# A change to a kernel

A Trainium2 kernel in raw Bass for eight cores. Each change is traced through the code before it is run; then its result is given, and at the end why.

## The inputs

From the reference program:

~~~python
kernel_name = 'mk_recurrent_d1_jaxref_1024_f14e6c'
~~~

The reference program's inputs, by name, type and shape, before any split over the cores:

~~~text
L0_attn_x: float32 [4, 4096, 1024]
L0_attn_Wq: float32 [1024, 1024]
L0_attn_bq: float32 [1024]
L0_attn_Wk: float32 [1024, 1024]
L0_attn_bk: float32 [1024]
L0_attn_Wv: float32 [1024, 1024]
L0_attn_bv: float32 [1024]
L0_attn_Wo: float32 [1024, 1024]
L0_attn_norm_w: float32 [64]
L0_ffn_gate_w: float32 [8, 1024]
L0_ffn_gate_b: float32 [8]
L0_ffn_expert_w: float32 [8, 1024, 1024]
L0_ffn_expert_b: float32 [8, 1024]
~~~

## The kernel

This version passes the check below. Parts that the changes do not touch are left out, as marked.

~~~python
import numpy as np
import ml_dtypes
import concourse.bass as bass
import concourse.mybir as mybir
from concourse.bass_utils import run_bass_kernel_spmd
from contextlib import ExitStack
F32 = mybir.dt.float32
BF16 = mybir.dt.bfloat16
U32 = mybir.dt.uint32
AF = mybir.ActivationFunctionType
ALU = mybir.AluOpType
AX = mybir.AxisListType
BF = ml_dtypes.bfloat16
# ... lines 14 to 22 stand in the diff
def make_cfg(S=4096, D=1024, NH=16, NE=8):
    cfg = dict(S=S, D=D, NH=NH, DH=64, NE=NE)
    cfg["C2"] = NH // 2
    cfg["KI"] = D // 128
    cfg["RC"] = S // 128
# ... lines 28 to 33 left out
def build_program(cfg):
    nc = bass.Bass("TRN2", target_bir_lowering=False)
    S, D, KI, C2, RC = cfg["S"], cfg["D"], cfg["KI"], cfg["C2"], cfg["RC"]
    SO, RCO, NE, NQG = cfg["SO"], cfg["RCO"], cfg["NE"], cfg["NQG"]
    NG = S // 512
    NGO = SO // 512
    NTILE = (2 * SO + 127 * NE) // 128
    dt = nc.dram_tensor
    x_d = dt("x", [S, D], F32, kind="ExternalInput")
    wq_d = dt("wq", [C2, 128, D], F32, kind="ExternalInput")
    wk_d = dt("wk", [C2, 128, D], F32, kind="ExternalInput")
    wv_d = dt("wv", [2, 4, 128, KI * 128], F32, kind="ExternalInput")
    wo_d = dt("wo", [C2, 128, D], F32, kind="ExternalInput")
    we_d = dt("we", [2 * KI, 4, 128, NE * 128], F32, kind="ExternalInput")
# ... lines 48 to 50 left out
    bqT_d = dt("bqT", [128, C2], F32, kind="ExternalInput")
    bkT_d = dt("bkT", [128, C2], F32, kind="ExternalInput")
# ... lines 53 to 61 left out
    s0_d = dt("slots0", [NTILE * 128, 2], U32, kind="ExternalInput")
    qsp_d = dt("qsp", [C2, 128, SO], BF16)
    kv_d = dt("kvsp", [NQG, C2, 128, 4, 512], BF16)
    zsp_d = dt("zsp", [C2, 128, SO], BF16)
    xn_d = dt("xnrows", [SO + 128, D], BF16)
    slot_d = dt("slots", [NTILE * 128, 2], U32)
    y_d = dt("yslots", [NTILE * 128, D], F32)
    out_d = dt("out", [SO, D], F32, kind="ExternalOutput")
    tiles = []
    for g in range(NG):
        tiles += [(g, "K", q) for q in range(4)]
        if g < NGO:
            tiles += [(g, "Q", q) for q in range(4)]
        tiles += [(g, "V", r) for r in range(4)]
    NT = len(tiles)
    n_kq = np.cumsum([t[1] != "V" for t in tiles])
    n_q = np.cumsum([t[1] == "Q" for t in tiles])
    n_v = np.cumsum([t[1] == "V" for t in tiles])
# ... lines 80 to 93 stand in the diff
            shapes.append((n, kn, j // 4 * 2048 + par * 512 + j % 4 * 128,
                           max(0, 128 * p), p >= 0 and par == 0))
# ... lines 96 to 115 stand in the diff
        if k + 1 < NTILE:
            chunks.append(("T", k + 1, 0))
        chunks.append(("H", k, 1))
    NLAST = len(chunks)
    chunks += [("B", rc, half) for rc in range(ROWS_IN) for half in range(2)]
    NBIAS = len(chunks)
    for rc in range(ROWS_IN):
        chunks += [("O", rc, 0), ("O", rc, 1)]
# ... lines 124 to 127 left out
    chunk_no = {ch: c for c, ch in enumerate(chunks)}
    pieces = []
    for c in range(NCH):
        if chunks[c][0] == "B":
            pieces.append((c, 0, 1, True))
        elif chunks[c][0] == "T":
            pieces.append((c, 0, KI, True))
# ... lines 135 to 137 left out
    stage = [(p[0] >= NLAST) + (p[0] >= NBIAS) for p in pieces]
    windows = [(CH_FROM, CH_TO), (B_FROM, B_TO), (O_FROM, O_TO)]
    def plan():
# ... lines 141 to 159 left out
        at = [([], []) for _ in range(NB + LAG // 2)]
# ... lines 161 to 206 left out
        for b in range(NB + LAG // 2):
# ... lines 208 to 236 left out
            if 2 * b >= LAG:
# ... lines 238 to 245 left out
                if b in z_of:
                    by_a = max(act, pe + 0.33) + 0.60
                    by_v = max(dve, pe + 0.33) + 0.69
                    z_end[z_of[b]] = min(by_a, by_v) + 0.1
                    if by_a < by_v:
                        act, z_who[z_of[b]] = by_a, "A"
                    else:
                        dve, z_who[z_of[b]] = by_v, "V"
                fill(b, 1, sorted(free_at(j) for j in range(7))[1])
        assert done == NP
        return (who, slot, z_who, chunk_who, at, held, ch_bank,
# ... lines 257 to 262 left out
    group_of = {c: b for b in range(len(chunk_at))
                for half in chunk_at[b] for c in half}
    assert len(group_of) == NCH
    z_at = {n: b for b, n in z_of.items()}
    first_y = group_of[NLAST - 1] + 1
    NZ = (NQG - 1) * C2
    assert first_y < z_at[NZ] and group_of[NLAST] >= first_y
    silu_at = {}
    for rc in range(ROWS_IN):
        silu_at.setdefault(group_of[chunk_no[("O", rc, 0)]], []).append(rc + 2)
    for rc in range(2):
# ... lines 274 to 279 stand in the diff
                              len(chunk_at) - 1), []).append(rc)
    n_act = np.cumsum([s[5] != "V" for s in steps])
    n_cpy = np.cumsum([0 if s[5] != "V" else 1 + (s[4] and s[3] < 384)
# ... lines 283 to 285 left out
    ended = [c for at in chunk_at for half in at for c in half]
    ch_no = {c: 1 + sum(ch_who[d] == ch_who[c] for d in ended[:i])
             for i, c in enumerate(ended)}
    es = ExitStack()
    sem = lambda name: es.enter_context(nc.semaphore(name))
    with es:
# ... lines 292 to 294 left out
        we = [sbt(f"we{j}", NE * 512, BF16) for j in range(2 * KI)]
        sb2 = sbt("sb2", 33824, BF16)
# ... lines 297 to 301 left out
        st_rs = sbt("st_rs", RC, F32)
        st_nb = sbt("st_nb", RC, F32)
        bqT = sbt("bqT", C2, F32)
        bkT = sbt("bkT", C2, F32)
# ... lines 306 to 326 left out
        wk, wv, wq = we[0:2], we[2:4], we[4:6]
        xnT = [we[6][:, :], we[7][:, :]]
        xbuf = [f32(we[8 + i // 2], 2048 * (i % 2), 1024) for i in range(8)]
        rope = [f32(we[12 + i], 0, 2048) for i in range(2)]
        tb = [f32(we[14 + i], 0, 2048) for i in range(2)]
        xnbf = [sb2[:, 1024 * i:1024 * i + 1024] for i in range(4)]
        sqb = [sb2[:, 4096 + 1024 * i:5120 + 1024 * i] for i in range(3)]
        kst = [sb2[:, 7168 + 1024 * i:8192 + 1024 * i] for i in range(4)]
        vst = [sb2[:, a:a + 2048] for a in (29728, 11264, 31776)]
        vtmp = [f32(sb2, 13312 + 2048 * i, 1024) for i in range(2)]
        lnq = [f32(sb2, 17408 + 1024 * i, 512) for i in range(2)]
        rq = [f32(sb2, 19456 + 1024 * i, 512) for i in range(2)]
        bv_bc = f32(sb2, 21504, D)
        RE = RCO * NE
        L, W, O1, O2, PRE, POS = (
            f32(sb2, 23552 + 2 * RE * i, RE) for i in range(6))
        XE = f32(sb2, 25088, NTILE * NE)
        TE = f32(sb2, 25712, NE * 16)
        TB = f32(sb2, 25968, NE * NE)
        MK = mkp[:, RE - NE:2 * RE - NE]
        M1, M2, R1, R2, DD, EX, DN, P1, P2 = (
# ... lines 348 to 354 stand in the diff
        zst = [sb2[:, 26656 + 512 * i:27168 + 512 * i] for i in range(2)]
        xs = [sb2[:, 27680 + 1024 * i:28704 + 1024 * i] for i in range(2)]
        xsT = [sb2[:, 29728 + 1024 * i:30752 + 1024 * i] for i in range(2)]
        yst = [f32(sb2, 31776, 1024), f32(early, 0, 1024)]
        zero = f32(sb2, 27680, 1024)
        y1 = [f32(we[i // 2], 2048 * (i % 2), 1024) for i in range(12)] * 2
        woT = [we[6 + hp // 4][:, 1024 * (hp % 4):1024 * (hp % 4) + 1024]
               for hp in range(C2)]
        zall = [we[8 + w // 2][:, 2048 * (w % 2):2048 * (w % 2) + 2048]
                for w in range(C2)]
        yo = [f32(we[12 + i // 2], 2048 * (i % 2), 1024) for i in range(4)]
        xc = [f32(we[14 + i // 2], 2048 * (i % 2), 1024) for i in range(4)]
        xnr = [f32(sb2, 27680 + 2048 * i, 1024) for i in range(2)]
# ... lines 368 to 400 left out
        s_vb, s_vm = sem("v_biased"), sem("v_scaled")
        s_kst = [sem(f"kq_stored{i}") for i in range(4)]
# ... lines 403 to 409 left out
        s_kv = [sem(f"ld_kv{i}") for i in range(C2)]
        s_qT = [sem(f"ld_q{i}") for i in range(4)]
        s_sc, s_act, s_cpy, s_own, s_av = (
            sem(n) for n in ("scores", "act_sq", "dve_cp", "dve_sq", "av"))
        s_zc, s_pm = sem("z_copied"), sem("masked")
        s_zout = [sem(f"z_stored{i}") for i in range(2)]
        s_xg = [sem(f"ld_xs{i}") for i in range(2)]
        s_mt, s_mh = sem("xs_turned"), sem("half_tile")
        s_mb, s_mo = sem("bias_tile"), sem("o_half")
        s_g1 = [sem(f"ld_first{i}") for i in range(4)]
        s_g2 = [sem(f"ld_second{i}") for i in range(4)]
        s_ca, s_cv = sem("chunk_out_act"), sem("chunk_out_dve")
        s_yo = [sem(f"y_stored{i}") for i in range(2)]
        s_xc = [sem(f"ld_xc{i}") for i in range(8)]
        s_zr = sem("ld_z")
        s_sil, s_xr, s_rs1, s_rs2 = (
            sem(n) for n in ("silu", "xn_row", "xn_gated", "rest"))
        s_fin = sem("final")
# ... lines 428 to 435 left out
        def last_tile(g):
            return max(n for n in range(NT) if tiles[n][0] == g)
# ... lines 438 to 443 left out
        def load_rope(E, g):
            if g >= 2:
                E.wait_ge(s_rot, 4 * int(n_kq[last_tile(g - 2)]))
# ... lines 447 to 449 left out
                    "j p r -> p j r")).then_inc(s_rope[g % 2], 16)
        def store_xn(E, rc):
# ... lines 452 to 466 stand in the diff
            for i in range(3):
                E.wait_ge(s_vout[i], 16 * ((n_first_v + 2 - i) // 3))
        def wait_projections(E):
            E.wait_ge(s_var, NKQ)
            E.wait_ge(s_gt, 2)
            E.wait_ge(s_rt, RT_END)
            for i in range(4):
                E.wait_ge(s_kst[i], 16 * (NKQ // 4))
                E.wait_ge(s_xno[i], 16 * RCO // 4)
# ... lines 476 to 489 stand in the diff
        def store_rows(E, k):
            for half in range(2):
                wait_chunk(E, chunk_no["H", k, half])
# ... lines 493 to 499 stand in the diff
                return zst[n % 2]
            E.wait_ge(s_mh, 2 * NTILE)
            return zall[w][:, qg * 512:(qg + 1) * 512]
        def wait_pat_free(E, i):
            if i >= NPAT:
                E.wait_ge(s_av, i - NPAT + 1)
            elif i == NPAT - 1:
                E.wait_ge(s_vm, 2 * RC)
        def wait_row_free(E, k):
            if k >= 2:
                E.wait_ge(s_yo[k % 2], 16 * (k // 2))
            elif k == 0:
                E.wait_ge(s_vout[2], 16 * (RC // 2 // 3))
            else:
                E.wait_ge(s_vm, 2 * RC)
        def wait_sum_free(E, rc):
            if rc >= 12:
                E.wait_ge(s_fin, rc - 11)
            else:
                E.wait_ge(s_mh, 2 * NTILE)
        def y1_half(rc, half):
            return y1[rc][:, half * 512:(half + 1) * 512]
        def wait_chunk(E, c):
            if ch_who[c] == "A":
                E.wait_ge(s_ca, ch_no[c])
            else:
                E.wait_ge(s_cv, ch_no[c])
        def wait_bank(E, before):
            if before is None:
# ... lines 529 to 536 left out
        def load_z(E, w):
            for i in range(2):
                E.wait_ge(s_zout[i], 16 * (NZ // 2))
# ... lines 540 to 542 left out
        def load_xc(E, rc):
            if rc >= 4:
                E.wait_ge(s_fin, rc - 3)
            E.dma_start(out=xc[rc % 4], in_=x_d[rc * 128:(rc + 1) * 128, :]
                        ).then_inc(s_xc[rc] if rc < 4 else s_xc[4 + rc % 4],
                                   16)
        def sync_program(E):
# ... lines 550 to 575 left out
            for n in range(NT):
                g, kind, q = tiles[n]
                if kind == "K" and 4 * g + 8 + q < RC:
                    load_x(E, 4 * g + 8 + q)
                if kind != "V":
                    m = int(n_kq[n]) - 1
                    if kind == "K":
# ... lines 583 to 585 left out
                    to = (kv_d[g % NGO, 2 * q:2 * q + 2, :, g // NGO, :]
                          if kind == "K" else
# ... lines 588 to 591 left out
                    ).then_inc(s_kst[m % 4], 16)
                if kind == "V":
                    rc = 4 * g + q
                    if q % 2 == 1:
                        j = rc // 2
                        E.wait_ge(s_vm, 2 * rc + 2)
                        E.dma_start(
                            out=kv_d[g % NGO, :, :, 2 + g // NGO,
                                     j % 2 * 256:j % 2 * 256 + 256].rearrange(
# ... lines 601 to 622 stand in the diff
                        load_rope(E, g + 2)
                    if g == NG - 2 and q == 3:
                        E.wait_ge(s_sca, 16 * 2 * RCO)
                        E.dma_start(
# ... lines 627 to 646 stand in the diff
                for rc in out_at.get(b, []):
                    E.wait_ge(s_fin, rc + 1)
                    E.dma_start(out=out_d[rc * 128:(rc + 1) * 128, :],
                                in_=yo[rc % 4]).then_inc(s_out[rc % 4], 16)
                    if rc + 4 < RCO:
                        load_xc(E, rc + 4)
            for rc in range(ROWS_IN, RCO):
                for half in range(2):
                    E.wait_ge(s_last[half], rc - ROWS_IN + 1)
                    E.dma_start(
                        out=out_d[rc * 128:(rc + 1) * 128,
                                  half * 512:(half + 1) * 512],
                        in_=yo[rc % 4][:, half * 512:(half + 1) * 512]
                    ).then_inc(s_lout[half], 16)
            for i in range(4):
                E.wait_ge(s_out[i], 16 * (ROWS_IN // 4))
            for half in range(2):
                E.wait_ge(s_lout[half], 16 * (RCO - ROWS_IN))
# ... lines 665 to 673 left out
        def pe_slot_free(E, n):
            if n >= 3:
                if tiles[n - 3][1] == "V":
                    E.wait_ge(s_vb, 2 * int(n_v[n - 3]))
                else:
                    E.wait_ge(s_sq, 2 * int(n_kq[n - 3]))
                    E.wait_ge(s_rot, 4 * int(n_kq[n - 3]))
# ... lines 681 to 696 left out
        def pe_var(E, n):
# ... lines 698 to 702 left out
            if kind == "K":
                if q == 0 and g >= 1:
                    E.wait_ge(s_vk, g)
                    E.wait_ge(s_le, min(g, NGO))
# ... lines 707 to 754 left out
        def pe_prefix(E):
            E.wait_ge(s_vk, NGO + 1)
# ... lines 757 to 770 left out
        def pe_gates(E, h):
            if h == 0:
                E.wait_ge(s_xnT, RC)
# ... lines 774 to 779 left out
                                 gd[:, rc * NE:(rc + 1) * NE], ident[:, :])
            mm.then_inc(s_gT, 1)
        def pe_scores(E, i):
# ... lines 783 to 797 stand in the diff
        def pe_av(E, i):
            n, kn, at, off, mask, who = steps[i]
            if who == "A":
                E.wait_ge(s_act, int(n_act[i]))
            elif who == "P":
                E.wait_ge(s_pm, int(n_masked[i]))
            else:
# ... lines 805 to 815 stand in the diff
            mm.then_inc(s_av, 1)
        def pe_bias(E, c):
            rc, half = chunks[c][1:]
# ... lines 819 to 822 left out
        def o_matmul(E, to, rc, half, hp):
            return E.matmul(to, zall[hp][:, rc * 128:(rc + 1) * 128],
                            woT[hp][:, half * 512:half * 512 + 512],
                            start=(hp == 0), stop=(hp == C2 - 1))
        def pe_out(E, c, lo, hi):
            rc, half = chunks[c][1:]
            if lo == 0:
                wait_bank(E, ch_bank[c][1])
                if rc == 0 and half == 0:
                    E.wait_ge(s_wo, 32)
                    E.wait_ge(s_zr, 16 * C2)
# ... lines 834 to 847 left out
        def pe_half(E, c, lo, hi, te):
            kind, k, half = chunks[c]
            at = [E.to_reg(te * 2 + WE_BASE + 8192 * (half * KI + ki))
                  for ki in range(lo, hi)]
            if lo == 0:
                wait_bank(E, ch_bank[c][1])
                wait_chunk(E, chunk_no["T", k, 0])
# ... lines 855 to 860 left out
            if hi == KI:
                mm.then_inc(s_mh, 1)
        def tensor_program(E):
# ... lines 864 to 872 left out
                if n >= 1 and tiles[n - 1][1] != "V":
                    pe_var(E, n - 1)
                if g + 1 < NG:
                    if n + 1 < NT and kind != "V" and tiles[n + 1][1] == "V":
# ... lines 877 to 884 left out
                if tiles[n] == (NGO, "V", 1):
                    pe_prefix(E)
                if tiles[n] == (NG - 1, "K", 1):
                    pe_gates(E, 0)
                if tiles[n] == (NG - 1, "V", 0):
                    pe_gates(E, 1)
            E.wait_ge(s_vb, 2 * RC)
            E.wait_ge(s_sq, 2 * NKQ)
            E.wait_ge(s_rot, 4 * NKQ)
            E.wait_ge(s_vk, NG)
# ... lines 895 to 930 left out
            E.wait_ge(s_zc, NQ - 1)
# ... lines 932 to 937 left out
            E.wait_ge(s_zc, NQ)
            for i in range(3):
                for half in range(2):
                    o_matmul(E, bank(tail_bank(i, half)),
                             ROWS_IN + i, half, C2 - 1).then_inc(s_o, 1)
# ... lines 943 to 948 left out
        def act_rstd(E, g):
            V = mv[:, 8 * (g % 2):8 * (g % 2) + 8].rearrange(
# ... lines 951 to 998 left out
        def act_rq(E, n):
            k = int(n_q[n]) - 1
            E.wait_ge(s_var, int(n_kq[n]))
# ... lines 1002 to 1023 left out
        def act_chunk(E, c):
# ... lines 1025 to 1033 left out
            else:
                E.wait_ge(s_mh, 2 * k + half + 1)
                wait_row_free(E, k)
                E.activation(yst[k % 2][:, half * 512:(half + 1) * 512], p,
                             AF.Copy, scale=gate_of(k)).then_inc(s_ca, 1)
        def act_z(E, n):
            E.wait_ge(s_av, end[n])
            E.copy(z_place(E, n), pz[:, :]).then_inc(s_zc, 1)
        def act_silu(E, rc):
            E.wait_ge(s_g2[rc % 4], 16 * (rc // 4 + 1))
            E.activation(y1[rc], y1[rc], AF.Silu).then_inc(s_sil, 1)
        def scalar_program(E):
            E.wait_ge(s_set, 5)
            act_rstd(E, 0)
            for r in range(4):
                act_norm(E, r)
# ... lines 1050 to 1053 left out
            for n in range(NT):
# ... lines 1055 to 1059 left out
                if g + 1 < NG:
                    if kind == "K" and q == (3 if g == 0 else 0):
                        act_rstd(E, g + 1)
                    if kind == "K" and q == 3 and g == 0:
                        for r in range(4):
                            act_norm(E, 4 + r)
                    if kind == "K" and q >= 1 and g >= 1:
# ... lines 1067 to 1073 left out
                if tiles[n] == (1, "K", 0):
                    E.wait_ge(s_z0, 1)
                    E.dma_start(out=xn_d[SO:SO + 128, :],
                                in_=sb2[:, 27680:28704]).then_inc(s_az, 16)
                if tiles[n] == (NGO, "V", 0):
                    E.wait_ge(s_rt, RT_DD)
                    E.activation(EX, DD, AF.Exp).then_inc(s_ge, 1)
                if tiles[n] == (NG - 1, "K", 2):
                    act_gates(E, 0)
                if tiles[n] == (NG - 1, "V", 1):
# ... lines 1084 to 1114 left out
        def dve_nb(E, g):
            V = mv[:, 8 * (g % 2):8 * (g % 2) + 8].rearrange(
                "p (r t) -> p r t", t=2)
            E.wait_ge(s_rs, g + 1)
            E.scalar_tensor_tensor(st_nb[:, 4 * g:4 * g + 4], V[:, :, 0],
                                   -1.0, st_rs[:, 4 * g:4 * g + 4],
                                   ALU.mult, ALU.mult).then_inc(s_nb, 1)
        def dve_rot(E, n):
# ... lines 1123 to 1132 left out
            for j in range(4):
# ... lines 1134 to 1136 left out
                E.scalar_tensor_tensor(
# ... lines 1138 to 1141 left out
                    ALU.add, ALU.mult).then_inc(s_rot, 1)
        def dve_rk2(E, g):
            n = [i for i in range(NT) if tiles[i] == (g, "K", 3)][0]
            E.wait_ge(s_var, int(n_kq[n]))
            E.tensor_scalar(vk[:, :], p6[:, 0:64], 1.0 / 64, EPS_RMS,
                            ALU.mult, ALU.add).then_inc(s_vk, 1)
            E.wait_ge(s_vk, g + 1)
            if g >= 2:
                E.wait_ge(s_vm, 8 * (g - 1))
# ... lines 1151 to 1159 left out
        def dve_q(E, n):
            m, k = int(n_kq[n]) - 1, int(n_q[n]) - 1
            E.wait_ge(s_rq, k + 1)
            if m >= 4:
                E.wait_ge(s_kst[m % 4], 16 * (m // 4))
            for eo in range(2):
                E.wait_ge(s_add, 2 * m + eo + 1)
                E.tensor_tensor(kst[m % 4][:, eo * 512:(eo + 1) * 512],
                                tb[m % 2][:, 512 * eo:512 * eo + 512],
                                rq[k % 2], ALU.mult).then_inc(s_qm, 1)
        def dve_v(E, n):
# ... lines 1171 to 1174 left out
            if rc >= 2:
                E.wait_ge(s_vm, 2 * (rc - 1))
            for half in range(2):
                E.wait_ge(s_pj, 2 * n + half + 1)
                E.tensor_tensor(vtmp[rc % 2][:, half * 512:(half + 1) * 512],
                                ptri[n % 3][:, half * 512:(half + 1) * 512],
                                bv_bc[:, half * 512:(half + 1) * 512],
                                ALU.add).then_inc(s_vb, 1)
        def dve_logits(E, g):
            E.wait_ge(s_lg, g + 1)
            E.tensor_tensor(
# ... lines 1186 to 1188 left out
                gb_bc[:, :].rearrange("p e -> p () e").broadcast_to(
                    [128, 4, NE]), ALU.add).then_inc(s_le, 1)
# ... lines 1191 to 1200 left out
        def dve_route_first(E):
            E.wait_ge(s_le, NGO)
# ... lines 1203 to 1227 left out
        def dve_route_both(E):
# ... lines 1229 to 1235 left out
            E.tensor_tensor(MK, O1, O2, ALU.add).then_inc(s_rt, 1)
        def dve_route_gates(E):
            E.wait_ge(s_ge, 1)
            E.tensor_single_scalar(DN, EX, 1.0, ALU.add).then_inc(s_rt, 1)
# ... lines 1240 to 1244 left out
            E.tensor_tensor(by_e(W), by_e(O1), over_e(g12[:, 0:RCO], RCO),
                            ALU.mult).then_inc(s_rt, 1)
            E.wait_ge(s_rt, 17)
            E.tensor_tensor(by_e(POS), by_e(O2),
                            over_e(g12[:, RCO:2 * RCO], RCO),
                            ALU.mult).then_inc(s_rt, 1)
            E.wait_ge(s_rt, 18)
            E.tensor_tensor(gd[:, :], W, POS, ALU.add).then_inc(s_rt, 1)
# ... lines 1253 to 1265 left out
        def dve_route_places(E):
# ... lines 1267 to 1272 left out
            E.tensor_tensor(TEND, TS, TL, ALU.add).then_inc(s_rt, 1)
# ... lines 1274 to 1277 left out
            E.tensor_tensor(W, O1, POS, ALU.mult).then_inc(s_rt, 1)
# ... lines 1279 to 1281 left out
            E.tensor_tensor(W, O2, POS, ALU.mult).then_inc(s_rt, 1)
# ... lines 1283 to 1290 left out
        def dve_route_tiles(E):
# ... lines 1292 to 1298 left out
            E.tensor_scalar(tex[:, :], TX, NE - 1.0, 512.0,
                            ALU.min, ALU.mult).then_inc(s_rt, 1)
        def dve_step(E, i):
# ... lines 1302 to 1305 left out
            S = pair(i, off)
            E.wait_ge(s_sc, i + 1)
            wait_pat_free(E, i)
            if mask:
                E.wait_ge(s_mk, 16)
                E.tensor_tensor(
                    P[:, :, 0:128], S[:, :, 0:128],
                    masks[:, :].rearrange("p q -> p () q").broadcast_to(
                        [128, 2, 128]), ALU.mult).then_inc(s_cpy, 1)
# ... lines 1315 to 1320 left out
            E.tensor_tensor(P, P, P, ALU.mult).then_inc(s_own, 1)
        def dve_z(E, n):
            E.wait_ge(s_av, end[n])
            E.tensor_copy(z_place(E, n), pz[:, :]).then_inc(s_zc, 1)
        def dve_chunk(E, c):
# ... lines 1326 to 1334 left out
            elif kind == "O":
# ... lines 1336 to 1339 left out
                E.tensor_tensor(yo[k % 4][:, half * 512:(half + 1) * 512], p,
                                y1[k][:, half * 512:(half + 1) * 512],
                                ALU.mult).then_inc(s_cv, 1)
            else:
                E.wait_ge(s_mh, 2 * k + half + 1)
                wait_row_free(E, k)
# ... lines 1346 to 1351 stand in the diff
            E.wait_ge(s_o, i + 1)
            E.wait_ge(s_sil, rc + 1)
            E.wait_ge(s_out[rc % 4], 16 * (ROWS_IN // 4))
            E.tensor_tensor(
                to, bank(tail_bank(rc - ROWS_IN, half)),
                y1[rc][:, half * 512:(half + 1) * 512], ALU.mult
            ).then_inc(s_te, 1)
            if half == 1:
                E.wait_ge(s_te, i + 1)
                E.wait_ge(s_rs2, rc + 1)
                E.tensor_tensor(to, to, xc[rc % 4][:, 512:1024], ALU.add
                                ).then_inc(s_last[1], 1)
        def vector_program(E):
# ... lines 1365 to 1373 left out
            for n in range(NT):
# ... lines 1375 to 1381 left out
                if n >= 1 and tiles[n - 1][1:] == ("K", 3):
# ... lines 1383 to 1387 left out
                if (g + 1 < NG and kind == "K"
                        and q == (3 if g == 0 else 0)):
                    dve_nb(E, g + 1)
                if g < NGO and kind == "V" and q == 3:
                    dve_logits(E, g)
                if tiles[n] == (NGO, "K", 1):
                    dve_route_first(E)
                if tiles[n] == (NGO, "K", 2):
                    dve_route_second(E)
                if tiles[n] == (NGO, "K", 3):
                    dve_route_both(E)
                if tiles[n] == (NGO, "V", 2):
                    dve_route_gates(E)
                if tiles[n] == (NGO, "V", 3):
                    dve_route_counts(E)
                if tiles[n] == (NGO + 1, "K", 0):
                    dve_route_places(E)
                if tiles[n] == (NGO + 1, "K", 1):
                    dve_route_tiles(E)
            for b in range(len(chunk_at)):
                if b < NB:
# ... lines 1409 to 1413 left out
                if b in z_of and z_who[z_of[b]] == "V":
                    dve_z(E, z_of[b])
# ... lines 1416 to 1421 stand in the diff
        def cast_block(E, j):
            E.dma_start(out=we[j][:, :].rearrange("p (s c) -> p s c", s=4),
                        in_=we_d[j].rearrange("s p c -> p s c")
                        ).then_inc(s_we, 16)
        def pool_mask(E, i):
            off, mask, who = steps[i][3:6]
            if who == "P":
# ... lines 1429 to 1431 left out
                E.tensor_tensor(
                    P, P, masks[:, :].rearrange("p q -> p () q").broadcast_to(
                        [128, 2, 128]), ALU.mult).then_inc(s_pm, 1)
# ... lines 1435 to 1440 left out
                    ap=sidx[:, 2 * k:2 * k + 1], axis=0)
            ).then_inc(s_xg[k % 2], 16)
        def gather_sum(E, rc, second):
            s, i = ((s_g1, rc), (s_g2, RCO + rc))[second]
            if second:
                E.wait_ge(s_g1[rc % 4], 16 * (rc // 4 + 1))
            else:
                for half in range(2):
                    wait_chunk(E, chunk_no["B", rc, half])
            E.indirect_dma_start(
                out=y1[rc], out_offset=None, in_=y_d[:, :],
                in_offset=bass.IndirectOffsetOnAxis(
                    ap=idx[:, i:i + 1], axis=0),
# ... lines 1454 to 1479 stand in the diff
                    out=wk[q // 2][:, q % 2 * 2048:q % 2 * 2048 + 2048].rearrange(
                        "p (c o) -> p c o", c=2),
                    in_=wk_d[2 * q:2 * q + 2].rearrange("c p o -> p c o")
# ... lines 1483 to 1500 left out
            for n in range(NT):
                g, kind, q = tiles[n]
                if kind == "V":
# ... lines 1504 to 1508 left out
                    for half in range(2):
                        E.wait_ge(s_vb, 2 * rc + half + 1)
                        E.tensor_tensor(
# ... lines 1512 to 1520 left out
                            ALU.mult).then_inc(s_vm, 1)
                else:
                    m = int(n_kq[n]) - 1
                    T = [tb[m % 2][:, 512 * j:512 * j + 512]
                         for j in range(4)]
                    if kind == "K" and m >= 4:
                        E.wait_ge(s_kst[m % 4], 16 * (m // 4))
                    for eo in range(2):
                        E.wait_ge(s_rot, 4 * m + 3 + eo)
                        to = (kst[m % 4][:, eo * 512:(eo + 1) * 512]
                              if kind == "K" else T[eo])
                        E.tensor_tensor(to, T[eo], T[2 + eo],
                                        ALU.add).then_inc(s_add, 1)
                if g in (NGO + 1, NGO + 2) and (kind, q) >= ("K", 1):
# ... lines 1535 to 1543 left out
                            in_=tokid[:, 2 * i:2 * i + 2],
                            in_offset=None).then_inc(s_sca, 16)
                    sent = min(sent + 3, 2 * RCO)
# ... lines 1547 to 1557 stand in the diff
            E.wait_ge(s_sid, 16)
            E.wait_ge(s_az, 16)
            for i in range(4):
# ... lines 1561 to 1568 stand in the diff
                    pool_mask(E, 2 * b + 1)
                if b in cast_at:
                    E.wait_ge(s_sc, 2 * b)
                    if cast_at[b] == 5:
                        E.wait_ge(s_av, end[1])
                    cast_block(E, cast_at[b])
                for c in sum(chunk_at[b - 1], []) if b >= 1 else []:
                    if chunks[c][0] == "T" and chunks[c][1] + 2 < NTILE:
                        gather_rows(E, chunks[c][1] + 2)
                if b == first_y:
                    E.wait_ge(s_mh, 2 * NTILE)
                    for i in range(2):
                        E.dma_start(
                            out=we[6 + i][:, :].rearrange(
                                "p (c o) -> p c o", c=4),
                            in_=wo_d[4 * i:4 * i + 4].rearrange(
                                "c p o -> p c o")).then_inc(s_wo, 16)
                    for w in range(C2):
                        load_z(E, w)
# ... lines 1588 to 1609 stand in the diff
                E.tensor_tensor(yo[rc % 4][:, 0:512], yo[rc % 4][:, 0:512],
                                xc[rc % 4][:, 0:512], ALU.add
                                ).then_inc(s_last[0], 1)
# ... lines 1613 to 1619 left out
def _perm_blocks(cfg, parity):
    RC = cfg["RC"]
    own = list(range(parity, RC, 2))
    return own + [(b - 1) % RC for b in own]
def _rope_tables(cfg, perm):
    S, DH = cfg["S"], 64
# ... lines 1626 to 1635 left out
def _consts(cfg, parity):
# ... lines 1637 to 1644 left out
    NE = cfg["NE"]
# ... lines 1646 to 1660 left out
def _core_inputs(cfg, core, ins):
    S, D, KI, C2 = cfg["S"], cfg["D"], cfg["KI"], cfg["C2"]
    NE = cfg["NE"]
# ... lines 1664 to 1688 left out
    we = np.ascontiguousarray(
# ... lines 1690 to 1714 left out
def _assemble(cfg, outs):
    S, D = cfg["S"], cfg["D"]
# ... lines 1717 to 1732 left out
~~~

## The check

Each version is built for the chip and then run in the instruction-level simulator with its race detector on. The run must end, and the outputs must be finite and agree with the reference within bounds. A version can fail by a data race, a semaphore race, a deadlock, NaN or inf, wrong values, a read of memory that it has not written, or a refusal by the build. The simulator fills memory that was never written with NaN and refuses most reads of bytes that still belong to an earlier tile.

## Change 1, to the kernel above

~~~diff
--- before.py
+++ after.py
@@ -14,9 +14,9 @@
 EPS_LN = 1e-5
 EPS_RMS = float(np.finfo(np.float32).eps)
 WE_BASE = 16512
-CH_FROM, CH_TO = 64, 204
-B_FROM, B_TO = 206, 224
-O_FROM, O_TO = 222, 316
+CH_FROM, CH_TO = 88, 206
+B_FROM, B_TO = 208, 222
+O_FROM, O_TO = 234, 316
 ROWS_IN = 12
 T_COST, MM_COST, PAIR_FIXED, PAIR_COL = 0.58, 0.2275, 0.055, 0.000417
 RT_DD, RT_MK, RT_GD, RT_PRE, RT_IDX, RT_END = 12, 13, 19, 21, 34, 37
@@ -80,14 +80,17 @@
     NKQ = int(n_kq[-1])
     n_qs = [int(n_q[n]) if tiles[n][1] == "Q" else 0
             for n in range(NT) if tiles[n][1] != "V"]
-    n_first_kq = int(max(n_kq[n] for n in range(NT) if tiles[n][0] == NGO))
-    n_first_v = 2 * NGO + 2
+    n_first_kq = int(max(n_kq[n] for n in range(NT)
+                         if tiles[n][0] == NGO + 1))
+    n_first_v = 2 * NGO + 4
     last_q = max(n for n in range(NT) if tiles[n][1] == "Q")
     last_k = max(n for n in range(NT) if tiles[n][1] == "K")
     NQ = C2 * NQG
+    units = ([(qg, w) for w in range(C2) for qg in range(2)]
+             + [(2, w) for w in range(C2)] + [(3, w) for w in range(C2)])
     shapes = []
     for n in range(NQ):
-        qg = n // C2
+        qg = units[n][0]
         for kn in range(8 * (qg + 1)):
             j, par = kn // 2, kn % 2
             p = j - 4 * qg
@@ -96,20 +99,20 @@
     NST = len(shapes)
     NB = NST // 2
     LAG, NPAT = 6, 8
-    steps_in = [8 * (n // C2 + 1) for n in range(NQ)]
+    steps_in = [8 * (qg + 1) for qg, w in units]
     first = [sum(steps_in[:n]) for n in range(NQ)]
     end = [first[n] + steps_in[n] for n in range(NQ)]
     start_of = {first[n] // 2: n for n in range(NQ)}
     z_of = {(end[n] - 1 + LAG) // 2: n for n in range(NQ)}
-    kv_base = [0, 2048, 0, 2048, 4096, 6144, 8192, 10240,
-               12288, 0, 4096, 8192, 12288, 0, 4096, 8192,
-               *[0, 8192] * 8]
-    def kv_after(n):
-        size = 2048 * (n // C2 + 1)
-        return max([m for m in range(2, n)
-                    if kv_base[m] < kv_base[n] + size and
-                    kv_base[n] < kv_base[m] + 2048 * (m // C2 + 1)],
-                   default=None)
+    load_of = [n // 2 if n < 2 * C2 else n - C2 for n in range(NQ)]
+    NL = 3 * C2
+    kv_groups = [2 + ld // C2 for ld in range(NL)]
+    kv_base = [0, 0, 4096, 8192, 12288, 0, 4096, 8192, *[0, 8192] * 8]
+    def kv_after(ld):
+        before = [m for m in range(1, ld)
+                  if kv_base[m] < kv_base[ld] + 2048 * kv_groups[ld] and
+                  kv_base[ld] < kv_base[m] + 2048 * kv_groups[m]]
+        return max(n for n in range(NQ) if load_of[n] == max(before))
     chunks = [("T", 0, 0)]
     for k in range(NTILE):
         chunks.append(("H", k, 0))
@@ -274,6 +277,15 @@
         silu_at.setdefault(group_of[NBIAS] - 1, []).insert(rc, rc)
     silu_at.setdefault(group_of[NCH - 1] + 1, []).extend(
         range(ROWS_IN + 2, RCO))
+    xn_at, final_at = {}, {}
+    for rc in range(2):
+        xn_at.setdefault(group_of[NBIAS] - 2, []).append(rc)
+    for rc in range(ROWS_IN):
+        b = group_of[chunk_no[("O", rc, 1)]]
+        xn_at.setdefault(min(b + 1, NB + 2), []).append(rc + 2)
+        final_at.setdefault(min(b + 2, NB + 2), []).append(rc)
+    for rc in range(ROWS_IN + 2, RCO):
+        xn_at.setdefault(NB + 2, []).append(rc)
     out_at = {}
     for rc in range(ROWS_IN):
         out_at.setdefault(min(group_of[chunk_no[("O", rc, 1)]] + 4,
@@ -348,7 +360,7 @@
             f32(sb2, 26224 + 2 * RCO * i, RCO) for i in range(9))
         CNT, TL, TS, TEND = (f32(sb2, 26512 + 16 * i, NE) for i in range(4))
         TX = f32(sb2, 26576, NTILE)
-        kv = [we[5] if n < 2 else sb2 for n in range(NQ)]
+        kv = [we[5] if ld == 0 else sb2 for ld in range(NL)]
         qT = [sb2[:, 17408 + 512 * i:17920 + 512 * i] for i in range(4)]
         pat = [sb2[:, a:a + 1024]
                for a in (*range(19456, 26624, 1024), 16384)]
@@ -452,15 +464,15 @@
             E.wait_ge(s_xn, rc + 1)
             E.dma_start(out=xn_d[rc * 128:(rc + 1) * 128, :],
                         in_=xnbf[rc % 4]).then_inc(s_xno[rc % 4], 16)
-        def load_kv(E, n):
-            qg, w = divmod(n, C2)
-            if n >= 9:
-                E.wait_ge(s_av, end[kv_after(n)])
+        def load_kv(E, ld):
+            if ld > C2 // 2:
+                E.wait_ge(s_av, end[kv_after(ld)])
+            n = kv_groups[ld]
             E.dma_start(
-                out=kv[n][:, kv_base[n]:kv_base[n] + 2048 * (qg + 1)]
-                .rearrange("p (g c) -> p g c", g=qg + 1),
-                in_=kv_d[0:qg + 1, w].rearrange("g p c r -> p g (c r)")
-            ).then_inc(s_kv[n % C2], 16)
+                out=kv[ld][:, kv_base[ld]:kv_base[ld] + 2048 * n]
+                .rearrange("p (g c) -> p g c", g=n),
+                in_=kv_d[0:n, ld % C2].rearrange("g p c r -> p g (c r)")
+            ).then_inc(s_kv[ld % C2], 16)
         def wait_first_stores(E):
             for i in range(4):
                 E.wait_ge(s_kst[i], 16 * (n_first_kq // 4))
@@ -476,14 +488,14 @@
             for i in range(3):
                 E.wait_ge(s_vout[i], 16 * ((RC // 2 + 2 - i) // 3))
         def load_q(E, n):
-            qg, w = divmod(n, C2)
+            qg, w = units[n]
             if n >= 4:
                 E.wait_ge(s_sc, end[n - 4])
             E.dma_start(out=qT[n % 4],
                         in_=qsp_d[w, :, qg * 512:(qg + 1) * 512]
                         ).then_inc(s_qT[n % 4], 16)
         def store_z(E, n):
-            qg, w = divmod(n, C2)
+            qg, w = units[n]
             E.wait_ge(s_zc, n + 1)
             E.dma_start(out=zsp_d[w, :, qg * 512:(qg + 1) * 512],
                         in_=zst[n % 2]).then_inc(s_zout[n % 2], 16)
@@ -493,7 +505,7 @@
             E.dma_start(out=y_d[k * 128:(k + 1) * 128, :], in_=yst[k % 2]
                         ).then_inc(s_yo[k % 2], 16)
         def z_place(E, n):
-            qg, w = divmod(n, C2)
+            qg, w = units[n]
             if n < NZ:
                 if n >= 2:
                     E.wait_ge(s_zout[n % 2], 16 * (n // 2))
@@ -601,22 +613,17 @@
                                 "w p c -> p w c"),
                             in_=vst[j % 3].rearrange("p (w c) -> p w c", w=C2)
                         ).then_inc(s_vout[j % 3], 16)
-                    if g == NG - 2 and q == 0:
+                    if g == NG - 1 and q == 0:
                         wait_first_stores(E)
-                        for n in range(2):
-                            load_q(E, n)
-                            load_kv(E, n)
-                        for n in range(2, 4):
+                        load_kv(E, 0)
+                        for n in range(4):
                             load_q(E, n)
                     if g == NG - 1 and q == 1:
                         E.wait_ge(s_tr, RC)
+                        load_kv(E, 1)
                         E.wait_ge(s_var, NKQ)
-                        for n in range(2, 5):
-                            load_kv(E, n)
-                        for i in range(4):
-                            E.wait_ge(s_kst[i], 16 * (NKQ // 4))
-                        load_kv(E, 5)
-                        load_kv(E, 6)
+                        E.wait_ge(s_kst[0], 16 * (NKQ // 4))
+                        load_kv(E, 2)
                     if g + 1 < NGO:
                         store_xn(E, 4 * g + 4 + q)
                     if q == 3 and g + 2 < NG:
@@ -627,20 +634,23 @@
                             out=sidx[:, :].rearrange("p (k o) -> p k o", o=2),
                             in_=slot_d.rearrange("(k p) o -> p k o", p=128)
                         ).then_inc(s_sid, 16)
+            for i in range(1, 4):
+                E.wait_ge(s_kst[i], 16 * (NKQ // 4))
             E.wait_ge(s_vout[1], 16 * (RC // 2 // 3))
-            load_kv(E, 7)
+            load_kv(E, 3)
             wait_projections(E)
-            load_kv(E, 8)
+            E.wait_ge(s_vm, 2 * RC)
+            load_kv(E, 4)
             for b in range(len(chunk_at)):
-                for n in range(9, NQ):
-                    if z_at[kv_after(n)] + 1 == b:
-                        load_kv(E, n)
+                if b - 1 in z_of and z_of[b - 1] < NZ:
+                    store_z(E, z_of[b - 1])
                 if b - 1 in start_of and start_of[b - 1] >= 1:
                     n = start_of[b - 1]
                     if n + 3 < NQ:
                         load_q(E, n + 3)
-                if b - 1 in z_of and z_of[b - 1] < NZ:
-                    store_z(E, z_of[b - 1])
+                for ld in range(C2 // 2 + 1, NL):
+                    if z_at[kv_after(ld)] + 1 == b:
+                        load_kv(E, ld)
                 for c in sum(chunk_at[b - 1], []) if b >= 1 else []:
                     if chunks[c][0] == "H" and chunks[c][2] == 1:
                         store_rows(E, chunks[c][1])
@@ -783,15 +793,16 @@
             n, kn, at, off, mask, who = steps[i]
             if kn == 0:
                 E.wait_ge(s_qT[n % 4], 16 * (n // 4 + 1))
-                E.wait_ge(s_kv[n % C2], 16 * (n // C2 + 1))
+                ld = load_of[n]
+                E.wait_ge(s_kv[ld % C2], 16 * (ld // C2 + 1))
             wait_bank(E, slot[i][1])
             if slot[i][2] != slot[i][1]:
                 wait_bank(E, slot[i][2])
-            at += kv_base[n]
+            at += kv_base[load_of[n]]
             for u in range(2):
                 mm = E.matmul(
                     bank(slot[i][0] + u)[:, off:512],
-                    kv[n][64 * u:64 * u + 64, at:at + 128],
+                    kv[load_of[n]][64 * u:64 * u + 64, at:at + 128],
                     qT[n % 4][64 * u:64 * u + 64, off:512],
                     start=True, stop=True, tile_position=(64 * u, 0))
             mm.then_inc(s_sc, 1)
@@ -805,11 +816,11 @@
                 E.wait_ge(s_own, int(n_own_sq[i]))
             if kn == 0 and n >= 1:
                 E.wait_ge(s_zc, n)
-            at += kv_base[n] + 1024
+            at += kv_base[load_of[n]] + 1024
             for u in range(2):
                 mm = E.matmul(
                     pz[64 * u:64 * u + 64, off:512],
-                    kv[n][:, at + u * 64:at + u * 64 + 64],
+                    kv[load_of[n]][:, at + u * 64:at + u * 64 + 64],
                     pat[i % NPAT][:, u * 512 + off:(u + 1) * 512],
                     start=(kn == 0), stop=(i == end[n] - 1),
                     tile_position=(0, 64 * u), skip_group_check=True)
@@ -1346,6 +1357,23 @@
                 E.tensor_single_scalar(
                     yst[k % 2][:, half * 512:(half + 1) * 512], p,
                     gate_of(k), ALU.mult).then_inc(s_cv, 1)
+        def dve_xn_row(E, rc):
+            if rc < 4:
+                E.wait_ge(s_xc[rc], 16)
+            else:
+                E.wait_ge(s_xc[4 + rc % 4], 16 * (rc // 4))
+            if rc >= 2:
+                E.wait_ge(s_rs2, rc - 1)
+            else:
+                E.wait_ge(s_mh, 2 * NTILE)
+            E.tensor_scalar(xnr[rc % 2], xc[rc % 4], st_rs[:, rc:rc + 1],
+                            st_nb[:, rc:rc + 1], ALU.mult, ALU.add
+                            ).then_inc(s_xr, 1)
+        def dve_final(E, rc):
+            wait_chunk(E, chunk_no["O", rc, 1])
+            E.wait_ge(s_rs2, rc + 1)
+            E.tensor_tensor(yo[rc % 4], yo[rc % 4], xc[rc % 4], ALU.add
+                            ).then_inc(s_fin, 1)
         def dve_last_rows(E, rc, half):
             i = 2 * (rc - ROWS_IN) + half
             to = yo[rc % 4][:, half * 512:(half + 1) * 512]
@@ -1416,6 +1444,10 @@
                 for c in chunk_at[b][1]:
                     if ch_who[c] == "V":
                         dve_chunk(E, c)
+                for rc in xn_at.get(b, []):
+                    dve_xn_row(E, rc)
+                for rc in final_at.get(b, []):
+                    dve_final(E, rc)
             for rc in range(ROWS_IN, RCO):
                 for half in range(2):
                     dve_last_rows(E, rc, half)
@@ -1454,26 +1486,11 @@
                 compute_op=ALU.add).then_inc(s[rc % 4], 16)
         def pool_rest(E, rc):
             t, x = xnr[rc % 2], xc[rc % 4]
-            if rc < 4:
-                E.wait_ge(s_xc[rc], 16)
-            else:
-                E.wait_ge(s_xc[4 + rc % 4], 16 * (rc // 4))
-            if rc >= 2:
-                E.wait_ge(s_rs2, rc - 1)
-            else:
-                E.wait_ge(s_mh, 2 * NTILE)
-            E.tensor_scalar(t, x, st_rs[:, rc:rc + 1], st_nb[:, rc:rc + 1],
-                            ALU.mult, ALU.add).then_inc(s_xr, 1)
             E.wait_ge(s_xr, rc + 1)
             E.wait_ge(s_sil, rc + 1)
             E.tensor_tensor(t, t, y1[rc], ALU.mult).then_inc(s_rs1, 1)
             E.wait_ge(s_rs1, rc + 1)
             E.tensor_tensor(x, x, t, ALU.add).then_inc(s_rs2, 1)
-        def pool_final(E, rc):
-            wait_chunk(E, chunk_no["O", rc, 1])
-            E.wait_ge(s_rs2, rc + 1)
-            E.tensor_tensor(yo[rc % 4], yo[rc % 4], xc[rc % 4], ALU.add
-                            ).then_inc(s_fin, 1)
         def gpsimd_program(E):
             for q in range(4):
                 E.dma_start(
@@ -1547,11 +1564,9 @@
                 if tiles[n] == (NGO, "K", 1):
                     E.wait_ge(s_pj, 2 * last_q + 2)
                     cast_block(E, 4)
-                if g == NG - 1 and (kind, q) in (("K", 1), ("K", 3),
-                                                 ("V", 1)):
+                if tiles[n] in ((NG - 2, "K", 3), (NG - 1, "K", 0)):
                     E.wait_ge(s_xn, RC)
-                    cast_block(E, {("K", 1): 8, ("K", 3): 9, ("V", 1): 10}
-                               [(kind, q)])
+                    cast_block(E, 8 if g == NG - 2 else 9)
             E.wait_ge(s_pj, 2 * NT)
             E.wait_ge(s_rot, 4 * NKQ)
             E.wait_ge(s_add, 2 * NKQ)
@@ -1561,8 +1576,8 @@
                 E.wait_ge(s_xno[i], 16 * RCO // 4)
             gather_rows(E, 0)
             gather_rows(E, 1)
-            cast_at = {2 + 3 * i: j for i, j in enumerate(
-                (11, 6, 12, 13, 14, 15, 0, 1, 2, 3, 7, 5))}
+            cast_at = {2 + 6 * i: j for i, j in enumerate(
+                (10, 11, 6, 12, 13, 14, 15, 0, 1, 2, 3, 7, 5))}
             for b in range(len(chunk_at)):
                 if b < NB:
                     pool_mask(E, 2 * b)
@@ -1588,22 +1603,18 @@
                     for i in range(2):
                         E.wait_ge(s_yo[i], 16 * ((NTILE + 1 - i) // 2))
                     for rc in range(4):
-                        gather_sum(E, rc, False)
-                    for rc in range(4):
                         load_xc(E, rc)
-                    gather_sum(E, 0, True)
-                    gather_sum(E, 1, True)
-            pool_rest(E, 0)
-            for rc in range(ROWS_IN):
-                gather_sum(E, rc + 4, False)
-                gather_sum(E, rc + 2, True)
-                pool_rest(E, rc + 1)
-                pool_final(E, rc)
-            for rc in range(ROWS_IN, RCO):
-                if rc + 2 < RCO:
+                    for rc in range(ROWS_IN + 6):
+                        if rc < ROWS_IN:
+                            gather_sum(E, rc, False)
+                        if rc >= 6:
+                            gather_sum(E, rc - 6, True)
+            for rc in range(RCO):
+                pool_rest(E, rc)
+                if 8 <= rc < ROWS_IN:
+                    gather_sum(E, rc + 4, False)
+                if 10 <= rc < ROWS_IN + 2:
                     gather_sum(E, rc + 2, True)
-                if rc + 1 < RCO:
-                    pool_rest(E, rc + 1)
             for rc in range(ROWS_IN, RCO):
                 E.wait_ge(s_te, 2 * (rc - ROWS_IN) + 1)
                 E.wait_ge(s_rs2, rc + 1)
~~~

### Trace

1. The hunks in order.
- Windows: CH 88–206, B 208–222, O 234–316.
- First-store counts rise; `units` replaces `divmod(n, C2)`.
- `load_of`, `kv_groups`, `kv_base`, `kv_after`: 24 kv loads for 32 units.
- `xn_at`, `final_at`: the groups for new DVE work.
- `kv`, `load_kv`, `load_q`, `store_z`, `z_place`: renumbered.
- Sync: first loads at (7,V,0) and (7,V,1), the rest after the tiles; loop order changed.
- PE: `pe_scores` and `pe_av` index by load.
- DVE: `dve_xn_row`, `dve_final` added, touching `xnr`, `xc`, `yo`, `s_xr`, `s_fin`.
- Pool: `pool_rest` shortened, `pool_final` removed, casts moved, gathers into `y1` on `s_g1`/`s_g2` regrouped.

2. Numbers: NG=8, NGO=4, RC=32, RCO=16, C2=8, NQ=32, NTILE=39, NKQ=48. Units 0..15 are (0,w),(1,w) in pairs, 16..23 are qg 2, 24..31 are qg 3. Total steps are 64+128+192+256=640, so NB=320. `kv_base` has 8+16=24 entries, equal to NL.

3. Do the early kv loads read finished DRAM? Load 0 reads kv_d[0:2], written by g=0,1,4,5. `n_first_kq`=40, so each `s_kst[i]` is awaited at 160; `n_first_v`=12 gives 64 on each `s_vout[i]`, for j=0..11. At (7,V,0) twelve stores per `s_kst` have been issued, but the writer of `kst[m % 4]` waits 16*(m//4), so store 12 implies eleven are complete. The value 160 is unambiguous. `s_vout[2]` has exactly four issued (j=2,5,8,11); the Pool's `vst` reuse lines are left out.

4. Do the destinations overlap live data? Load 1 takes sb2 0..4096, the `xnbf` range, after `s_tr` RC. Load 2 takes 4096..8192, `sqb` and `kst[0]`, after `s_var` 48 and `s_kst[0]` 192. Load 3 takes 8192..12288, `kst[1..3]` and part of `vst[1]`, after the three kst waits and `s_vout[1]` 80 (j=1,4,7,10,13: five stores). Load 4 takes 12288..16384, `vst[1]` and `vtmp`, after `s_vm` 64. All are held.

5. Later loads: load 5 overlaps load 1, so `kv_after` is unit 3. Load 8 at [0,6144) overlaps 1,2,5,6, giving unit 13, and unit 16 uses it. Load 9 at [8192,14336) gives unit 15, and unit 17 uses it. The last, load 23, waits on load 21 (unit 29) and serves unit 31. Each is issued at `z_at`+1, before its user starts. `s_kv[ld % C2]` rises 16, 32, 48, and the next load on one semaphore is issued only after the earlier users' scores. Units 0 and 1 both await 16 while load 8 is still unissued.

6. z: units below 24 have qg 0..2 and go through `zst`; units 24..31 have qg 3. `load_z` waits 16*12 on each `s_zout`, matching 24 stores. end[23]=384 puts its z at group 194, before `first_y`. end[24]=416 gives z at 210, so `first_y` < 210 holds if the last H ends by 206.

7. Casts: the printed order after block 4 stays 8, 9, 10, 11, 6, ..., 5. They sit at b=2..74, before group 88. Block 5 waits `s_av` end[1]=24, both users of load 0. Block 8 at (6,K,3) waits `s_xn` RC; the norm placement for row 31 is partly left out, so a stall there is neither shown nor excluded.

8. DVE additions: `dve_xn_row` reads `xc` in SBUF after `s_xc`, with row slots freed by `s_rs2` rc-1. `dve_final` waits chunk O(rc,1) and `s_rs2` rc+1. Its increment also serves `wait_sum_free` for B rows from 12 up. Could DVE wait there for its own later final? The lines placing those B chunks are left out, so this stays undecided.

9. Does the Pool block at `first_y` starve masks? `gather_sum(E, rc, False)` for rc up to 11 now waits B chunks through roughly group 222. Unit 25 occupies groups 208..223, with masked steps 440..446 in groups 220..223; their av comes from group 223. With B done by 222 the mask is not yet needed. If `first_y` is 207, unit 24's last masked step 414 is handled before the block. No cycle is shown.

10. The gather semaphores. The new loop is:
`for rc in range(ROWS_IN + 6): if rc < ROWS_IN: gather_sum(E, rc, False)` and `if rc >= 6: gather_sum(E, rc - 6, True)`.
Trips rc=0..5 issue first gathers 0..5. Each adds 16 to `s_g1[rc % 4]`: gathers 0 and 4 both use `s_g1[0]`, 1 and 5 `s_g1[1]`. Trip 6 issues gather 6 on `s_g1[2]`, then second gather 0 waits `s_g1[0]` ≥ 16*(0//4+1)=16.

11. Does anything make gather 4 follow gather 0's completion? `gather_sum(4, False)` waits only for chunks B(4,0) and B(4,1). These write `y1[4]`, a fresh buffer; `wait_sum_free` asks `s_mh` below row 12, nothing about `s_g1`. The four `load_xc` calls add no gather wait. Queue order is no help: the Trainium skill's DMA page says two DMAs through one engine's queue are not ordered in their writes, and that two in flight on one semaphore let the first's wait pass on the second's increments.

12. Previously first gather 4 stood after `pool_rest(E, 0)`, which waits `s_sil` 1, hence `s_g2[0]` 16, hence gather 0 complete. Four first gathers had four semaphores. That chain is gone. In trip 6 the value 16 on `s_g1[0]` can come from gather 0 or gather 4. Second gather 0 then accumulates into `y1[0]` beside a possibly unfinished accumulate.

13. A middle trip: rc=10 issues first gather 10 on `s_g1[2]` and second gather 4 on `s_g2[0]` after `s_g1[0]` ≥ 32, with gather 8 already in flight on the same semaphore. Nothing orders second gather 4 behind second gather 0, while `act_silu(0)` waits `s_g2[0]` ≥ 16. The ambiguity repeats. In trip 17 second gather 11 waits 48 on `s_g1[3]`, the full total so far, which is clean.

14. Weighing: kv renumbering, store counts and cast order close. The mask stall and the DVE self-wait are possible only through unseen placement. The shared `s_g1` slot is ambiguous by construction whatever the schedule, and it is the wait on which the y1 accumulation order rests. The forecast is a semaphore race at second gather 0's wait on `s_g1[0]`.

Verdict before the run: it fails with a semaphore race (chance of passing: 12 in 100).

### Result

The version failed with a semaphore race.

~~~text
SemaphoreRace: Pool (I-15012) waits for semaphore $201 ld_first0 >= 16, which can be met by Pool (I-14987) (incremented it to 16) and also by Pool (I-15003) (incremented it to 32): on hardware the wait may pass after either.
~~~

## Trying a fix

Steps 10 to 12 found it: `$201 ld_first0` is `s_g1[0]`, I-14987 is first gather 0 and I-15003 first gather 4, unordered before second gather 0's wait for 16. A repair can order each gather behind its predecessor on the slot; step 13's `s_g2` needs a repair too.

~~~diff
--- before.py
+++ after.py
@@ -1475,4 +1475,6 @@
         def gather_sum(E, rc, second):
             s, i = ((s_g1, rc), (s_g2, RCO + rc))[second]
+            if rc >= 4:
+                E.wait_ge(s[rc % 4], 16 * (rc // 4))
             if second:
                 E.wait_ge(s_g1[rc % 4], 16 * (rc // 4 + 1))
~~~

Gather 4 is now issued only after the full 16 of gather 0 on its slot, so its increment follows the count that second gather 0 or `act_silu(0)` awaits; 8 and 12 repeat this at 32 and 48. The awaited DMAs are already issued, so the new waits close no cycle, and no semaphore is added. The risks left are the Pool block before the masks and DVE waiting for its own `s_fin`, which rest on left-out placement. Chance of passing: 77 in 100.

The patched version passed the check.

The patched version passed, so the simulator meets neither a race nor a deadlock; it was not run on a chip. The patch cures the fault: in both lists each gather from row 4 on is issued after its slot's earlier gather has completed. It gives up the overlap of gathers four rows apart within one list. The printed lines show no other place to mend. The `s_g1` and `s_g2` waits were not tested apart.

## Why change 1 failed

The deciding rule, from the message and the Trainium skill's DMA page, is that two DMAs in flight may not share a semaphore when a wait asks for the earlier one's count alone: the later one's early engine completions can fill the count. Before the change, second gather 0 and its wait also stood ahead of first gather 4 in the Pool's program. On a chip (not run) second gather 0 could accumulate into `y1[0]` beside the first, which that page says loses additions. So the hazard exists on a chip too.

The trace in hindsight. The forecast was right, and steps 10 to 12 decided it. The recount agrees: 640 steps, 24 loads, `n_first_kq` 40, end[23] = 384, groups 208 to 223 for unit 25, and 48 on `s_g1[3]` for row 11. Step 13's same ambiguity on `s_g2` is real and also gone in the patched version. Steps 3, 7 and 8 rested partly on left-out lines, as did step 6 where it puts group 194 before `first_y`, and step 9 on a guessed end of the B chunks. The failing run does not settle the self-wait of step 8 or the mask stall of step 9. The patched version keeps that code, so its pass settles, for the simulator, the stall of step 7, the self-wait of step 8 and the mask stall of step 9.

To carry over. When DMAs that rotate over a few completion semaphores are issued further ahead, look at each wait that counts only the earlier DMAs on its semaphore, and check that every later one is issued after that wait or after the full count of the earlier ones. A wait by the issuing engine itself for the total of all those issued so far, as in trip 17 of step 13, has that order already.
